# A change to a kernel

A Trainium2 kernel in raw Bass for eight cores. Each change is traced through the code before it is run; then its result is given, and at the end why.

## The inputs

From the reference program:

~~~python
kernel_name = 'mk_recurrent_d1_jaxref_1024_73f9ab'
def setup_inputs(seed: int = 0):
    np.random.seed(seed)
    _w = jnp.asarray
    def _L0_attn_setup():
        import jax, jax.numpy as jnp
        import numpy as np
        BS, L, D, N = (4, 2048, 1024, 16)
        key = jax.random.key(seed)
        ks = jax.random.split(key, 8)
        s = 1.0 / np.sqrt(D)
        x = jax.random.normal(ks[0], (BS, L, D), dtype=jnp.float32)
        W1 = jax.random.uniform(ks[1], (D, D), jnp.float32, -s, s)
        b1 = jax.random.uniform(ks[2], (D,), jnp.float32, -s, s)
        W2 = jax.random.uniform(ks[3], (D, N), jnp.float32, -s, s)
        b2 = jax.random.uniform(ks[4], (N,), jnp.float32, -s, s)
        W3 = jax.random.uniform(ks[5], (D, N), jnp.float32, -s, s)
        b3 = jax.random.uniform(ks[6], (N,), jnp.float32, -s, s)
        A = jax.random.normal(ks[7], (D, N), jnp.float32) * np.sqrt(2.0 / (D + N))
        return {'x': x, 'W1': W1, 'b1': b1, 'W2': W2, 'b2': b2, 'W3': W3, 'b3': b3, 'A': A}
    _L0_attn_in = _L0_attn_setup()
    def _L0_ffn_setup():
        import jax, jax.numpy as jnp
        import numpy as np
        IN_FEATURES = 1024
        ACT_BITS = 4
        def _hadamard(size: int) -> np.ndarray:
            h = np.array([[1.0]], dtype=np.float64)
            while h.shape[0] < size:
                h = np.block([[h, h], [h, -h]])
            return (h / np.sqrt(size)).astype(np.float32)
        def _quantize_activations(x, bits=ACT_BITS):
            pos = 2 ** (bits - 1) - 1
            neg = 2 ** (bits - 1)
            scale = jnp.clip(jnp.max(jnp.abs(jax.lax.stop_gradient(x)), axis=-1, keepdims=True), 1e-05) / pos
            q = jnp.clip(jnp.round(x / scale), -neg, pos) * scale
            return x + jax.lax.stop_gradient(q - x)
        def _ternary_quantize_ste(w):
            scale = jnp.clip(jnp.mean(jnp.abs(jax.lax.stop_gradient(w)), axis=1, keepdims=True), 1e-05)
            n = w / scale
            tern = jnp.where(n > 0.5, 1.0, jnp.where(n < -0.5, -1.0, 0.0))
            q = tern * scale
            return w + jax.lax.stop_gradient(q - w)
        key = jax.random.key(seed)
        k1, k2 = jax.random.split(key)
        x = jax.random.normal(k1, (8, 8192, IN_FEATURES), dtype=jnp.float32)
        bound = 1.0 / np.sqrt(IN_FEATURES)
        weight = jax.random.uniform(k2, (1024, IN_FEATURES), dtype=jnp.float32, minval=-bound, maxval=bound)
        return {'x': x, 'weight': weight}
    _L0_ffn_in = _L0_ffn_setup()
    _d = {
        "L0_attn_x": _L0_attn_in["x"],
        "L0_attn_W1": _L0_attn_in["W1"],
        "L0_attn_b1": _L0_attn_in["b1"],
        "L0_attn_W2": _L0_attn_in["W2"],
        "L0_attn_b2": _L0_attn_in["b2"],
        "L0_attn_W3": _L0_attn_in["W3"],
        "L0_attn_b3": _L0_attn_in["b3"],
        "L0_attn_A": _L0_attn_in["A"],
        "L0_ffn_weight": _L0_ffn_in["weight"],
    }
    _x0 = _d["L0_attn_x"]
    _d["L0_attn_x"] = jax.random.normal(jax.random.fold_in(jax.random.key(seed), 1), (2, 16384, 1024), dtype=_x0.dtype)
    del _x0
    return _d
~~~

## The kernel

This version passes the check below.

~~~python
import numpy as np
import ml_dtypes
from contextlib import ExitStack
import concourse.bass as bass
import concourse.mybir as mybir
from concourse.bass_utils import run_bass_kernel_spmd
F32 = mybir.dt.float32
BF16 = mybir.dt.bfloat16
F16 = mybir.dt.float16
AF = mybir.ActivationFunctionType
ALU = mybir.AluOpType
AX = mybir.AxisListType
NCORES = 8
DM = 1024
TPC = 32768 // NCORES
NT = TPC // 128
KC = 8
F = 2
LAG = 1
C0 = LAG
NX = 12
XL = NX - LAG - 2
NXN = F + 3
NXT = F + 2
NQT = F + LAG + 1
NQD = 4
NP = 4
NS = 8
LT = NT - 1
D_TAIL = NT - 2
TX = 4
TQ = 2
XS = (2, 3)
def _hadamard256_packed():
    h = np.array([[1.0]], dtype=np.float64)
    while h.shape[0] < 256:
        h = np.block([[h, h], [h, -h]])
    h = (h / 32.0).astype(np.float32)
    packed = h.reshape(2, 128, 256).transpose(1, 0, 2).reshape(128, 512)
    return np.ascontiguousarray(np.concatenate([packed, np.eye(128)], axis=1)).astype(np.float16)
def build_nc(nt=NT):
    nc = bass.Bass("TRN2", target_bir_lowering=False)
    x_hbm = nc.dram_tensor("x", [nt * 128, DM], F32, kind="ExternalInput").ap()
    w1_hbm = nc.dram_tensor("w1", [DM, DM], F32, kind="ExternalInput").ap()
    w23_hbm = nc.dram_tensor("w23", [128, KC * 32], F32, kind="ExternalInput").ap()
    b1_hbm = nc.dram_tensor("b1r", [1, DM], F32, kind="ExternalInput").ap()
    b23_hbm = nc.dram_tensor("b23r", [1, 32], F32, kind="ExternalInput").ap()
    wf_hbm = nc.dram_tensor("wf", [DM, DM], F32, kind="ExternalInput").ap()
    h_hbm = nc.dram_tensor("hpk", [128, 640], F16, kind="ExternalInput").ap()
    out_hbm = nc.dram_tensor("out", [nt * 128, DM], F32, kind="ExternalOutput").ap()
    with ExitStack() as es:
        S = lambda n, sh, dt: es.enter_context(nc.sbuf_tensor(n, sh, dt))
        SEM = lambda n: es.enter_context(nc.semaphore(n))
        W1c = [S(f"W1c{i}", [128, DM], BF16) for i in range(KC)]
        ternT = S("ternT", [128, KC * DM], BF16)
        Hs = S("Hs", [128, 640], F16)
        W23s = S("W23s", [128, KC * 32], BF16)
        b1f = S("b1f", [1, DM], F32)
        b23f = S("b23f", [1, 32], F32)
        ones = S("ones", [1, 128], BF16)
        w1r = S("w1r", [128, DM], BF16)
        c160 = S("c160", [128, 1], F32)
        ceps = S("ceps", [128, 1], F32)
        tgt = [S(f"tgt{i}", [128, DM], BF16) for i in range(2)]
        tlt = [S(f"tlt{i}", [128, DM], BF16) for i in range(2)]
        absum = S("absum", [128, KC], F32)
        sw = S("sw", [128, KC], F32)
        nsw = S("nsw", [128, KC], F32)
        swh = S("swh", [128, KC], F32)
        nswh = S("nswh", [128, KC], F32)
        wfx = [S(f"wfx{i}", [128, DM], F32) for i in range(2)]
        xb = [S(f"xb{i}", [128, DM], F32) for i in range(NX)]
        st6 = [S(f"st6_{i}", [128, 12], F32) for i in range(2)]
        mv = [S(f"mv{i}", [128, 2], F32) for i in range(4)]
        lnv = [S(f"lnv{i}", [128, 1], F32) for i in range(2)]
        rs = [S(f"rs{i}", [128, 1], F32) for i in range(4)]
        nm = [S(f"nm{i}", [128, 1], F32) for i in range(4)]
        xn = [S(f"xn{i}", [128, DM], F16) for i in range(NXN)]
        xnT = [S(f"xnT{i}", [128, DM], F16) for i in range(NXT)]
        uv = S("uv", [128, DM], F16)
        wq = [S(f"wq{i}", [128, DM], F16) for i in range(2)]
        mx = S("mx", [128, 1], F32)
        nsa = [S(f"nsa{i}", [128, 1], F32) for i in range(NS)]
        ninv = [S(f"ninv{i}", [128, 1], F32) for i in range(2)]
        cw = S("cw", [128, 16], F32)
        bc = S("bc", [128, 16], F32)
        dot = [S(f"dot{i}", [128, 1], F32) for i in range(2)]
        ncc = [S(f"ncc{i}", [128, 1], F32) for i in range(NS)]
        xqm = [S(f"xqm{i}", [128, DM], BF16) for i in range(2)]
        xqb = [S(f"xqb{i}", [128, DM], BF16) for i in range(2)]
        xqT = [S(f"xqT{i}", [128, DM], BF16) for i in range(NQT)]
        ez = S("ez", [128, DM], F32)
        delta = [S(f"delta{i}", [128, DM], F16) for i in range(2)]
        qd = [S(f"qd{i}", [128, DM], F16) for i in range(NQD)]
        eo = S("eo", [128, DM], F32)
        lo = S("lo", [128, DM], F32)
        sg = [S(f"sg{i}", [128, DM], F16) for i in range(2)]
        p = [S(f"p{i}", [128, DM], F32) for i in range(NP)]
        wfst = [p[0], p[1], p[2], p[3], eo, lo, wfx[0], wfx[1]]
        psZ = es.enter_context(nc.psum_tensor("psZ", [128, DM], F32))
        psH = es.enter_context(nc.psum_tensor("psH", [128, DM], F32))
        psO = [es.enter_context(nc.psum_tensor(f"psO{i}", [128, DM], F32)) for i in range(2)]
        sHS = SEM("sHS"); sW23 = SEM("sW23"); sB1 = SEM("sB1"); sB23 = SEM("sB23")
        sW1 = [SEM(f"sW1_{i}") for i in range(KC)]
        sWF = [SEM(f"sWF_{i}") for i in range(KC)]
        sX = [SEM(f"sX_{i}") for i in range(NX)]
        sXS = {t: SEM(f"sXS_{t}") for t in XS}
        sXNT = [SEM(f"sXNT_{i}") for i in range(NXT)]
        sXQT = [SEM(f"sXQT_{i}") for i in range(NQT)]
        sST = [SEM(f"sST_{i}") for i in range(NP)]
        sSE = [SEM(f"sSE_{i}") for i in range(3)]
        pZ = SEM("pZ"); pO = SEM("pO"); pB = SEM("pB"); pH = SEM("pH"); pT = SEM("pT"); pX = SEM("pX"); pQ = SEM("pQ")
        pR23 = SEM("pR23"); pR1 = SEM("pR1")
        aXN = SEM("aXN"); aLV = SEM("aLV"); aRS = SEM("aRS"); aEZ = SEM("aEZ"); aLZ = SEM("aLZ"); aR1 = SEM("aR1")
        aRD = SEM("aRD"); aEO = SEM("aEO"); aLO = SEM("aLO"); aSG = SEM("aSG"); aAB = SEM("aAB"); aTE = SEM("aTE"); aXT = SEM("aXT"); aQT = SEM("aQT")
        vK = SEM("vK"); vONE = SEM("vONE"); vSR1 = SEM("vSR1"); vSR23 = SEM("vSR23"); vON = SEM("vON"); vCW = SEM("vCW"); vDOT = SEM("vDOT"); vU = SEM("vU"); vW = SEM("vW"); vP = SEM("vP")
        vQ = SEM("vQ"); vQS = SEM("vQS"); vMX = SEM("vMX"); vNS = SEM("vNS"); vNI = SEM("vNI"); vNC = SEM("vNC")
        vST = SEM("vST"); vMV = SEM("vMV"); vNM = SEM("vNM"); vSH = SEM("vSH"); vD = SEM("vD")
        vSW = SEM("vSW"); vTG = SEM("vTG")
        gD = SEM("gD"); gB1 = SEM("gB1"); gB23 = SEM("gB23")
        W23s3 = W23s[:].rearrange("p (c n) -> p c n", c=KC)
        ternT3 = ternT[:].rearrange("p (c n) -> p c n", c=KC)
        T3 = lambda b: b[:].rearrange("p (c n) -> p c n", c=KC)
        def wait_x(eng, t):
            if t in XS:
                eng.wait_ge(sXS[t], 16)
            else:
                eng.wait_ge(sX[t % NX], 16 * len([u for u in range(t % NX, t + 1, NX) if u not in XS]))
        def wait_xnt(eng, t):
            if t < TX:
                eng.wait_ge(aXT, t + 1)
            else:
                eng.wait_ge(sXNT[t % NXT], 16 * len([u for u in range(TX, t + 1) if u % NXT == t % NXT]))
        def wait_xqt(eng, t):
            if t < TQ:
                eng.wait_ge(aQT, t + 1)
            else:
                eng.wait_ge(sXQT[t % NQT], 16 * len([u for u in range(TQ, t + 1) if u % NQT == t % NQT]))
        block = es.enter_context(nc.Block())
        @block.sync
        def _(sp):
            def load(t):
                if t >= NX:
                    if t - NX < D_TAIL:
                        sp.wait_ge(gD, t - NX + 1)
                sp.dma_start(out=xb[t % NX][:], in_=x_hbm[t * 128:(t + 1) * 128, :]).then_inc(sX[t % NX], 16)
            load(0)
            sp.dma_start(out=Hs[:], in_=h_hbm[:]).then_inc(sHS, 16)
            load(1)
            sp.dma_start(out=b23f[:], in_=b23_hbm[:]).then_inc(sB23, 16)
            sp.dma_start(out=b1f[:], in_=b1_hbm[:]).then_inc(sB1, 16)
            for t in range(4, C0 + XL):
                sp.wait_ge(sWF[min(KC - 1, t + 1)], 16)
                load(t)
            for c in range(C0, nt):
                t = c + F + 1
                if TX <= t < nt:
                    sp.wait_ge(aXN, t + 1)
                    if t >= NXT:
                        sp.wait_ge(pZ, t - NXT + 1)
                    sp.dma_start(out=T3(xnT[t % NXT]), in_=T3(xn[t % NXN]),
                                 transpose=True).then_inc(sXNT[t % NXT], 16)
                t = c + F - 1
                if TQ <= t < nt:
                    sp.wait_ge(vSH, t + 1)
                    if t >= NQT:
                        sp.wait_ge(pO, 2 * (t - NQT) + 2)
                    sp.dma_start(out=T3(xqT[t % NQT]), in_=T3(xqb[t % 2]),
                                 transpose=True).then_inc(sXQT[t % NQT], 16)
                if c + XL < nt:
                    load(c + XL)
            sp.wait_ge(vD, 1)
            sp.dma_start(out=out_hbm[D_TAIL * 128:(D_TAIL + 1) * 128, :], in_=p[D_TAIL % NP][:]).then_inc(sSE[0], 16)
            for h in range(2):
                sp.wait_ge(vD, LT - D_TAIL + h + 1)
                sp.dma_start(out=out_hbm[LT * 128:(LT + 1) * 128, h * 512:(h + 1) * 512],
                             in_=p[LT % NP][:, h * 512:(h + 1) * 512]).then_inc(sSE[1 + h], 16)
            for s in sSE:
                sp.wait_ge(s, 16)
        @block.tensor
        def _(pe):
            def z1_first():
                wait_xnt(pe, 0)
                pe.wait_ge(vDOT, 1)
                for ic in range(KC):
                    if ic == 0:
                        pe.wait_ge(gB1, 1)
                    else:
                        pe.wait_ge(vSR1, ic + 1)
                    for h in range(2):
                        last = pe.matmul(psZ[:, h * 512:(h + 1) * 512], xnT[0][:, ic * 128:(ic + 1) * 128],
                                         W1c[ic][:, h * 512:(h + 1) * 512], start=(ic == 0), stop=(ic == KC - 1))
                last.then_inc(pZ, 1)
            def z1(t, h):
                if h == 0:
                    wait_xnt(pe, t)
                else:
                    pe.wait_ge(vDOT, t + 1)
                for ic in range(KC):
                    last = pe.matmul(psZ[:, h * 512:(h + 1) * 512], xnT[t % NXT][:, ic * 128:(ic + 1) * 128],
                                     W1c[ic][:, h * 512:(h + 1) * 512], start=(ic == 0), stop=(ic == KC - 1))
                if h == 1:
                    last.then_inc(pZ, 1)
            def o3(t, h):
                o = psO[t % 2]
                if h == 0:
                    if t == 0:
                        pe.wait_ge(aTE, KC)
                    wait_xqt(pe, t)
                    if t >= 2:
                        pe.wait_ge(vP, t - 1)
                for ic in range(KC):
                    last = pe.matmul(o[:, h * 512:(h + 1) * 512], xqT[t % NQT][:, ic * 128:(ic + 1) * 128],
                                     ternT[:, ic * DM + h * 512:ic * DM + (h + 1) * 512],
                                     start=(ic == 0), stop=(ic == KC - 1))
                last.then_inc(pO, 1)
            def bcm(t):
                wait_xnt(pe, t)
                pe.wait_ge(vON, t + 1)
                if t == 0:
                    pe.wait_ge(gB23, 1)
                    pe.wait_ge(aR1, 1)
                else:
                    pe.wait_ge(aEZ, t)
                for ic in range(KC):
                    last = pe.matmul(psZ[:, 512:544], xnT[t % NXT][:, ic * 128:(ic + 1) * 128],
                                     W23s[:, ic * 32:(ic + 1) * 32], start=(ic == 0), stop=(ic == KC - 1))
                last.then_inc(pB, 1)
            def xh(t):
                pe.wait_ge(vW, t + 1)
                if t >= 1:
                    pe.wait_ge(aRD, t)
                else:
                    pe.wait_ge(vSR23, 1)
                for a in range(4):
                    for k in range(2):
                        last = pe.matmul(psH[:, a * 256:(a + 1) * 256],
                                         wq[t % 2][:, (2 * a + k) * 128:(2 * a + k + 1) * 128],
                                         Hs[:, k * 256:(k + 1) * 256], start=(k == 0), stop=(k == 1))
                last.then_inc(pH, 1)
            def turn(oc, b):
                pe.wait_ge(vTG, 2 * oc + 2)
                for ic in range(KC):
                    sl = slice(ic * 128, (ic + 1) * 128)
                    pe.matmul(psO[b][:, sl], tgt[oc % 2][:, sl], Hs[:, 512:640], start=True, stop=False)
                    last = pe.matmul(psO[b][:, sl], tlt[oc % 2][:, sl], Hs[:, 512:640], start=False, stop=True)
                last.then_inc(pT, 1)
            def turn_x(t, b):
                pe.wait_ge(aXN, t + 1)
                for ic in range(KC):
                    sl = slice(ic * 128, (ic + 1) * 128)
                    last = pe.matmul(psO[b][:, sl], xn[t % NXN][:, sl], Hs[:, 512:640], start=True, stop=True)
                last.then_inc(pX, 1)
            def turn_q(t, b):
                pe.wait_ge(vSH, t + 1)
                for ic in range(KC):
                    sl = slice(ic * 128, (ic + 1) * 128)
                    last = pe.matmul(psO[b][:, sl], xqb[t % 2][:, sl], Hs[:, 512:640], start=True, stop=True)
                last.then_inc(pQ, 1)
            def spread_w23():
                pe.wait_ge(vONE, 1)
                pe.wait_ge(sW23, 16)
                pe.matmul(psH[:, 0:32], ones[:], W23s[0:1, 0:32], start=True, stop=True).then_inc(pR23, 1)
            def spread_w1():
                pe.wait_ge(sW1[0], 16)
                for h in range(2):
                    last = pe.matmul(psZ[:, h * 512:(h + 1) * 512], ones[:], W1c[0][0:1, h * 512:(h + 1) * 512],
                                     start=True, stop=True)
                last.then_inc(pR1, 1)
            spread_w23()
            pe.wait_ge(sHS, 16)
            turn_x(0, 0)
            spread_w1()
            xh(0)
            bcm(0)
            turn_x(1, 1)
            pe.wait_ge(aXT, 1)
            turn(0, 0)
            pe.wait_ge(aXT, 2)
            turn_x(2, 1)
            pe.wait_ge(aTE, 1)
            turn(1, 0)
            xh(1)
            pe.wait_ge(aXT, 3)
            turn(2, 1)
            pe.wait_ge(aTE, 2)
            turn(3, 0)
            pe.wait_ge(aTE, 3)
            turn_q(0, 1)
            pe.wait_ge(aTE, 4)
            turn_q(1, 0)
            z1_first()
            pe.wait_ge(aQT, 1)
            turn(4, 1)
            pe.wait_ge(aQT, 2)
            turn_x(3, 0)
            bcm(1)
            pe.wait_ge(aTE, 5)
            turn(5, 1)
            pe.wait_ge(aXT, 4)
            turn(6, 0)
            pe.wait_ge(aTE, 6)
            turn(7, 1)
            z1(1, 0)
            xh(2)
            z1(1, 1)
            for c in range(C0, nt + LAG):
                if C0 < c < nt:
                    z1(c, 0)
                    z1(c, 1)
                if 0 <= c - LAG < nt:
                    o3(c - LAG, 0)
                if c + 1 < nt:
                    bcm(c + 1)
                if 0 <= c - LAG < nt:
                    o3(c - LAG, 1)
                if c + F < nt:
                    xh(c + F)
        @block.scalar
        def _(ac):
            ac.preload_act_table_set("natural_log_exp_and_others")
            def rstd(t):
                if t == 0:
                    ac.wait_ge(vK, 2)
                ac.wait_ge(vMV, t + 1)
                ac.activation(lnv[t % 2][:], mv[t % 4][:, 1:2], AF.Ln, bias=ceps[:]).then_inc(aLV, 1)
                ac.wait_ge(aLV, t + 1)
                ac.activation(rs[t % 4][:], lnv[t % 2][:], AF.Exp, scale=-0.5).then_inc(aRS, 1)
            def normal(t):
                ac.wait_ge(vNM, t + 1)
                if t >= NXN:
                    ac.wait_ge(vQ, t - NXN + 1)
                ac.activation(xn[t % NXN][:], xb[t % NX][:], AF.Identity,
                              bias=nm[t % 4][:], scale=rs[t % 4][:]).then_inc(aXN, 1)
            def evac_x(t, b):
                ac.wait_ge(pX, t + 1)
                ac.activation(xnT[t % NXT][:], psO[b][:], AF.Copy).then_inc(aXT, 1)
            def evac_q(t, b):
                ac.wait_ge(pQ, t + 1)
                ac.activation(xqT[t % NQT][:], psO[b][:], AF.Copy).then_inc(aQT, 1)
            def evac_w1r():
                ac.wait_ge(pR1, 1)
                ac.activation(w1r[:], psZ[:], AF.Copy).then_inc(aR1, 1)
            def round_q(t):
                ac.wait_ge(vNI, t + 1)
                if t >= 2:
                    ac.wait_ge(vSH, t - 1)
                ac.activation(xqm[t % 2][:], psH[:], AF.Identity, scale=ninv[t % 2][:],
                              bias=c160[:]).then_inc(aRD, 1)
            def exp_z(t):
                ac.wait_ge(pZ, t + 1)
                ac.activation(ez[:], psZ[:], AF.Exp).then_inc(aEZ, 1)
            def softplus(t):
                ac.wait_ge(aEZ, t + 1)
                if t >= 2:
                    ac.wait_ge(vQ, t - 1)
                ac.activation(delta[t % 2][:], ez[:], AF.Ln, bias=1.0).then_inc(aLZ, 1)
            def gate(t):
                ac.wait_ge(pO, 2 * t + 2)
                ac.activation(eo[:], psO[t % 2][:], AF.Exp, scale=nsa[t % NS][:]).then_inc(aEO, 1)
                ac.wait_ge(aEO, t + 1)
                ac.activation(lo[:], eo[:], AF.Ln, bias=1.0).then_inc(aLO, 1)
                ac.wait_ge(aLO, t + 1)
                if t >= 2:
                    ac.wait_ge(vQS, t - 1)
                ac.activation(sg[t % 2][:], lo[:], AF.Exp, scale=-1.0).then_inc(aSG, 1)
            def gate_half(t, h):
                sl = slice(h * 512, (h + 1) * 512)
                ac.wait_ge(pO, 2 * t + h + 1)
                ac.activation(eo[:, sl], psO[t % 2][:, sl], AF.Exp, scale=nsa[t % NS][:]).then_inc(aEO, 1)
                ac.wait_ge(aEO, t + h + 1)
                ac.activation(lo[:, sl], eo[:, sl], AF.Ln, bias=1.0).then_inc(aLO, 1)
                ac.wait_ge(aLO, t + h + 1)
                if h == 0:
                    ac.wait_ge(vQS, t - 1)
                ac.activation(sg[t % 2][:, sl], lo[:, sl], AF.Exp, scale=-1.0).then_inc(aSG, 1)
            def rowabs(oc):
                ac.wait_ge(sWF[oc], 16)
                if oc >= 2:
                    ac.wait_ge(aAB, oc - 1)
                ac.activation(sg[oc % 2][:], wfst[oc][:], AF.Abs, accum_out=absum[:, oc:oc + 1]).then_inc(aAB, 1)
            def evac_t(oc, b):
                ac.wait_ge(pT, oc + 1)
                ac.activation(ternT3[:, :, oc * 128:(oc + 1) * 128], T3(psO[b]),
                              AF.Copy).then_inc(aTE, 1)
            rstd(0)
            normal(0)
            rowabs(0)
            evac_x(0, 0)
            rstd(1)
            evac_w1r()
            rowabs(1)
            rstd(2)
            normal(1)
            rowabs(2)
            normal(2)
            rowabs(3)
            evac_x(1, 1)
            round_q(0)
            rowabs(4)
            evac_t(0, 0)
            evac_x(2, 1)
            evac_t(1, 0)
            evac_t(2, 1)
            round_q(1)
            evac_t(3, 0)
            evac_q(0, 1)
            rowabs(5)
            evac_q(1, 0)
            rowabs(6)
            rstd(3)
            rowabs(7)
            normal(3)
            exp_z(0)
            evac_t(4, 1)
            evac_x(3, 0)
            softplus(0)
            evac_t(5, 1)
            rstd(4)
            evac_t(6, 0)
            evac_t(7, 1)
            for c in range(C0, nt + LAG):
                if c + F - 1 < nt:
                    round_q(c + F - 1)
                if c < nt:
                    exp_z(c)
                if c + F + 1 < nt:
                    normal(c + F + 1)
                if c < nt:
                    softplus(c)
                if c + F + 2 < nt:
                    rstd(c + F + 2)
                if c - LAG == LT:
                    gate_half(LT, 0)
                    gate_half(LT, 1)
                else:
                    gate(c - LAG)
        @block.vector
        def _(dv):
            dv.memset(c160[:], 160.0).then_inc(vK, 1)
            dv.memset(ceps[:], 1e-5).then_inc(vK, 1)
            dv.memset(ones[:], 1.0).then_inc(vONE, 1)
            def stats(t):
                wait_x(dv, t)
                for half in range(2):
                    dv.bn_stats(st6[t % 2][:, 6 * half:6 * half + 6],
                                xb[t % NX][:, 512 * half:512 * half + 512]).then_inc(vST, 1)
            def aggr(t):
                dv.wait_ge(vST, 2 * t + 2)
                dv.bn_aggr(mv[t % 4][:], st6[t % 2][:]).then_inc(vMV, 1)
            def negmean(t):
                dv.wait_ge(aRS, t + 1)
                dv.tensor_scalar(nm[t % 4][:], mv[t % 4][:, 0:1], rs[t % 4][:], -1.0,
                                 ALU.mult, ALU.mult).then_inc(vNM, 1)
            def butterfly(t):
                xT = xnT[t % NXT]
                wait_xnt(dv, t)
                dv.tensor_tensor(uv[:, 0:512], xT[:, 0:512], xT[:, 512:DM], ALU.add).then_inc(vU, 1)
                dv.tensor_tensor(uv[:, 512:DM], xT[:, 0:512], xT[:, 512:DM], ALU.subtract).then_inc(vU, 1)
                u3 = uv[:].rearrange("p (a b n) -> p a b n", a=2, b=2)
                w3 = wq[t % 2][:].rearrange("p (a b n) -> p a b n", a=2, b=2)
                dv.wait_ge(vU, 2 * t + 2)
                if t >= 2:
                    dv.wait_ge(pH, t - 1)
                dv.tensor_tensor(w3[:, :, 0, :], u3[:, :, 0, :], u3[:, :, 1, :], ALU.add)
                dv.tensor_tensor(w3[:, :, 1, :], u3[:, :, 0, :], u3[:, :, 1, :], ALU.subtract).then_inc(vW, 1)
                dv.memset(xnT[t % NXT][0:1, 0:128], 1.0).then_inc(vON, 1)
            def absmax(t):
                dv.wait_ge(pH, t + 1)
                dv.tensor_reduce(mx[:], psH[:], AX.X, ALU.max, apply_absolute_value=True).then_inc(vMX, 1)
                dv.wait_ge(vMX, t + 1)
                dv.tensor_scalar(nsa[t % NS][:], mx[:], 1e-5, -1.0 / 7.0, ALU.max, ALU.mult).then_inc(vNS, 1)
                dv.wait_ge(vNS, t + 1)
                dv.reciprocal(ninv[t % 2][:], nsa[t % NS][:]).then_inc(vNI, 1)
            def shift(t):
                dv.wait_ge(aRD, t + 1)
                if TQ <= t - 2:
                    wait_xqt(dv, t - 2)
                elif t >= 2:
                    dv.wait_ge(pQ, t - 1)
                dv.tensor_scalar(xqb[t % 2][:], xqm[t % 2][:], -160.0, -1.0, ALU.add, ALU.mult).then_inc(vSH, 1)
            def bcdot(t):
                dv.wait_ge(pB, t + 1)
                dv.tensor_copy(cw[:], psZ[:, 528:544]).then_inc(vCW, 1)
                dv.wait_ge(vCW, t + 1)
                dv.scalar_tensor_tensor(bc[:], psZ[:, 512:528], 1.0, cw[:], ALU.mult, ALU.mult,
                                        accum_out=dot[t % 2][:]).then_inc(vDOT, 1)
            def negscale(t):
                dv.wait_ge(vDOT, t + 1)
                dv.tensor_scalar(ncc[t % NS][:], dot[t % 2][:], nsa[t % NS][:], None,
                                 ALU.mult).then_inc(vNC, 1)
            def times_delta(t):
                dv.wait_ge(aLZ, t + 1)
                dv.tensor_tensor(qd[t % NQD][:], xn[t % NXN][:], delta[t % 2][:], ALU.mult).then_inc(vQ, 1)
            def times_gate(t):
                dv.wait_ge(aSG, t + 1)
                dv.wait_ge(vQ, t + 1)
                dv.tensor_tensor(qd[t % NQD][:], qd[t % NQD][:], sg[t % 2][:], ALU.mult).then_inc(vQS, 1)
            def product(t):
                dv.wait_ge(vQS, t + 1)
                dv.wait_ge(vNC, t + 1)
                if t >= NP:
                    dv.wait_ge(sST[t % NP], 16 * (t // NP))
                dv.scalar_tensor_tensor(p[t % NP][:], psO[t % 2][:], ncc[t % NS][:], qd[t % NQD][:],
                                        ALU.mult, ALU.mult).then_inc(vP, 1)
                if t >= D_TAIL:
                    dv.wait_ge(vP, t + 1)
                    dv.tensor_tensor(p[t % NP][:], xb[t % NX][:], p[t % NP][:], ALU.subtract).then_inc(vD, 1)
            def end_half(t, h):
                sl = slice(h * 512, (h + 1) * 512)
                dv.wait_ge(aSG, t + h + 1)
                dv.tensor_tensor(qd[t % NQD][:, sl], qd[t % NQD][:, sl], sg[t % 2][:, sl], ALU.mult).then_inc(vQS, 1)
                dv.wait_ge(vQS, t + h + 1)
                if h == 0:
                    dv.wait_ge(sST[t % NP], 16 * (t // NP))
                dv.scalar_tensor_tensor(p[t % NP][:, sl], psO[t % 2][:, sl], ncc[t % NS][:], qd[t % NQD][:, sl],
                                        ALU.mult, ALU.mult).then_inc(vP, 1)
                dv.wait_ge(vP, t + h + 1)
                dv.tensor_tensor(p[t % NP][:, sl], xb[t % NX][:, sl], p[t % NP][:, sl], ALU.subtract).then_inc(vD, 1)
            def less_row0(ic):
                if ic == 0:
                    dv.wait_ge(aR1, 1)
                dv.wait_ge(sW1[ic], 16)
                dv.tensor_tensor(W1c[ic][:], W1c[ic][:], w1r[:], ALU.subtract).then_inc(vSR1, 1)
            def less_row0_23():
                dv.wait_ge(pR23, 1)
                dv.tensor_tensor(W23s3, W23s3, psH[:, 0:32].unsqueeze(1).broadcast_to([128, KC, 32]),
                                 ALU.subtract).then_inc(vSR23, 1)
            def scales(a, b):
                dv.wait_ge(aAB, b)
                dv.tensor_scalar(swh[:, a:b], absum[:, a:b], 0.5 / DM, 0.5e-5, ALU.mult, ALU.max)
                dv.tensor_scalar(sw[:, a:b], absum[:, a:b], 1.0 / DM, 1e-5, ALU.mult, ALU.max)
                dv.tensor_scalar(nswh[:, a:b], absum[:, a:b], -0.5 / DM, -0.5e-5, ALU.mult, ALU.min)
                dv.tensor_scalar(nsw[:, a:b], absum[:, a:b], -1.0 / DM, -1e-5, ALU.mult, ALU.min).then_inc(vSW, 1)
                dv.wait_ge(vSW, b // 2)
            def prep(oc):
                w = wfst[oc]
                if oc >= 2:
                    dv.wait_ge(pT, oc - 1)
                dv.tensor_scalar(tgt[oc % 2][:], w[:], swh[:, oc:oc + 1], sw[:, oc:oc + 1],
                                 ALU.is_gt, ALU.mult).then_inc(vTG, 1)
                dv.tensor_scalar(tlt[oc % 2][:], w[:], nswh[:, oc:oc + 1], nsw[:, oc:oc + 1],
                                 ALU.is_lt, ALU.mult).then_inc(vTG, 1)
            stats(0)
            aggr(0)
            less_row0_23()
            negmean(0)
            stats(1)
            aggr(1)
            stats(2)
            butterfly(0)
            less_row0(0)
            aggr(2)
            scales(0, 2)
            negmean(1)
            prep(0)
            negmean(2)
            prep(1)
            absmax(0)
            scales(2, 4)
            less_row0(1)
            prep(2)
            less_row0(2)
            butterfly(1)
            less_row0(3)
            prep(3)
            absmax(1)
            less_row0(4)
            shift(0)
            less_row0(5)
            shift(1)
            less_row0(6)
            bcdot(0)
            less_row0(7)
            negscale(0)
            stats(3)
            scales(4, 6)
            aggr(3)
            prep(4)
            negmean(3)
            prep(5)
            scales(6, 8)
            stats(4)
            prep(6)
            aggr(4)
            bcdot(1)
            prep(7)
            stats(5)
            negmean(4)
            aggr(5)
            butterfly(2)
            for c in range(C0, nt + LAG + 1):
                if C0 < c < nt:
                    bcdot(c)
                if c + F - 1 < nt:
                    absmax(c + F - 1)
                if c + F < nt:
                    butterfly(c + F)
                if 0 <= c - 1 < nt:
                    times_delta(c - 1)
                if 0 <= c - 1 - LAG < LT:
                    times_gate(c - 1 - LAG)
                if c + F - 1 < nt:
                    shift(c + F - 1)
                if 0 <= c - 1 - LAG < LT:
                    product(c - 1 - LAG)
                if c - 1 - LAG == LT:
                    end_half(LT, 0)
                    end_half(LT, 1)
                if c + F + 3 < nt:
                    stats(c + F + 3)
                if c < nt:
                    negscale(c)
                if c + F + 3 < nt:
                    aggr(c + F + 3)
                if c + F + 2 < nt:
                    negmean(c + F + 2)
        @block.gpsimd
        def _(g):
            def load_w1(ic):
                g.dma_start(out=W1c[ic][:], in_=w1_hbm[ic * 128:(ic + 1) * 128, :]).then_inc(sW1[ic], 16)
            def load_wf(oc):
                g.dma_start(out=wfst[oc][:], in_=wf_hbm[oc * 128:(oc + 1) * 128, :]).then_inc(sWF[oc], 16)
            g.dma_start(out=W23s[:], in_=w23_hbm[:]).then_inc(sW23, 16)
            load_wf(0)
            g.dma_start(out=xb[2][:], in_=x_hbm[2 * 128:3 * 128, :]).then_inc(sXS[2], 16)
            load_w1(0)
            load_wf(1)
            g.dma_start(out=xb[3][:], in_=x_hbm[3 * 128:4 * 128, :]).then_inc(sXS[3], 16)
            load_wf(2)
            load_wf(3)
            load_wf(4)
            for ic in range(1, KC):
                load_w1(ic)
            for oc in range(5, KC):
                load_wf(oc)
            g.wait_ge(vSR23, 1)
            g.wait_ge(sB23, 16)
            g.tensor_copy(W23s[0:1, 0:32], b23f[:]).then_inc(gB23, 1)
            g.wait_ge(vSR1, 1)
            g.wait_ge(sB1, 16)
            g.tensor_copy(W1c[0][0:1, :], b1f[:]).then_inc(gB1, 1)
            for t in range(D_TAIL):
                g.wait_ge(vP, t + 1)
                g.tensor_tensor(p[t % NP][:], xb[t % NX][:], p[t % NP][:], ALU.subtract).then_inc(gD, 1)
                g.wait_ge(gD, t + 1)
                g.dma_start(out=out_hbm[t * 128:(t + 1) * 128, :], in_=p[t % NP][:]).then_inc(sST[t % NP], 16)
            for s in range(NP):
                g.wait_ge(sST[s], 16 * len(range(s, D_TAIL, NP)))
    return nc
_CACHE = {}
def kernel(L0_attn_x, L0_attn_W1, L0_attn_b1, L0_attn_W2, L0_attn_b2,
           L0_attn_W3, L0_attn_b3, L0_attn_A, L0_ffn_weight):
    del L0_attn_A
    x = np.ascontiguousarray(np.asarray(L0_attn_x, dtype=np.float32).reshape(32768, DM))
    W1 = np.ascontiguousarray(np.asarray(L0_attn_W1, dtype=np.float32))
    W23 = np.concatenate([np.asarray(L0_attn_W2, dtype=np.float32), np.asarray(L0_attn_W3, dtype=np.float32)], axis=1)
    W23 = np.ascontiguousarray(W23.reshape(KC, 128, 32).transpose(1, 0, 2).reshape(128, KC * 32))
    b1r = np.ascontiguousarray(np.asarray(L0_attn_b1, dtype=np.float32).reshape(1, DM))
    b23r = np.ascontiguousarray(np.concatenate(
        [np.asarray(L0_attn_b2, dtype=np.float32), np.asarray(L0_attn_b3, dtype=np.float32)]).reshape(1, 32))
    wf = np.ascontiguousarray(np.asarray(L0_ffn_weight, dtype=np.float32))
    if "nc" not in _CACHE:
        _CACHE["nc"] = build_nc()
        _CACHE["hpk"] = _hadamard256_packed()
    nc = _CACHE["nc"]
    common = dict(w1=W1, w23=W23, b1r=b1r, b23r=b23r, wf=wf, hpk=_CACHE["hpk"])
    in_maps = [dict(common, x=np.ascontiguousarray(x[i * TPC:(i + 1) * TPC])) for i in range(NCORES)]
    res = run_bass_kernel_spmd(nc, in_maps, core_ids=list(range(NCORES)))
    out = np.concatenate([np.asarray(r["out"]) for r in res.results], axis=0)
    return out.reshape(2, 16384, DM)
~~~

## The check

Each version is built for the chip and then run in the instruction-level simulator with its race detector on. The run must end, and the outputs must be finite and agree with the reference within bounds. A version can fail by a data race, a semaphore race, a deadlock, NaN or inf, wrong values, a read of memory that it has not written, or a refusal by the build. The simulator fills memory that was never written with NaN and refuses most reads of bytes that still belong to an earlier tile.

## Change 1, to the kernel above

~~~diff
--- before.py
+++ after.py
@@ -145,8 +145,8 @@
                         sp.wait_ge(gD, t - NX + 1)
                 sp.dma_start(out=xb[t % NX][:], in_=x_hbm[t * 128:(t + 1) * 128, :]).then_inc(sX[t % NX], 16)
             load(0)
+            load(1)
             sp.dma_start(out=Hs[:], in_=h_hbm[:]).then_inc(sHS, 16)
-            load(1)
             sp.dma_start(out=b23f[:], in_=b23_hbm[:]).then_inc(sB23, 16)
             sp.dma_start(out=b1f[:], in_=b1_hbm[:]).then_inc(sB1, 16)
             for t in range(4, C0 + XL):
@@ -206,6 +206,7 @@
                 if h == 0:
                     if t == 0:
                         pe.wait_ge(aTE, KC)
+                        pe.wait_ge(aXT, TX)
                     wait_xqt(pe, t)
                     if t >= 2:
                         pe.wait_ge(vP, t - 1)
@@ -219,7 +220,6 @@
                 pe.wait_ge(vON, t + 1)
                 if t == 0:
                     pe.wait_ge(gB23, 1)
-                    pe.wait_ge(aR1, 1)
                 else:
                     pe.wait_ge(aEZ, t)
                 for ic in range(KC):
@@ -230,8 +230,6 @@
                 pe.wait_ge(vW, t + 1)
                 if t >= 1:
                     pe.wait_ge(aRD, t)
-                else:
-                    pe.wait_ge(vSR23, 1)
                 for a in range(4):
                     for k in range(2):
                         last = pe.matmul(psH[:, a * 256:(a + 1) * 256],
@@ -258,64 +256,68 @@
                     last = pe.matmul(psO[b][:, sl], xqb[t % 2][:, sl], Hs[:, 512:640], start=True, stop=True)
                 last.then_inc(pQ, 1)
             def spread_w23():
+                pe.wait_ge(sW23, 16)
+                pe.wait_ge(aR1, 1)
+                pe.matmul(psZ[:, 0:32], ones[:], W23s[0:1, 0:32], start=True, stop=True).then_inc(pR23, 1)
+            def spread_w1():
                 pe.wait_ge(vONE, 1)
-                pe.wait_ge(sW23, 16)
-                pe.matmul(psH[:, 0:32], ones[:], W23s[0:1, 0:32], start=True, stop=True).then_inc(pR23, 1)
-            def spread_w1():
                 pe.wait_ge(sW1[0], 16)
                 for h in range(2):
                     last = pe.matmul(psZ[:, h * 512:(h + 1) * 512], ones[:], W1c[0][0:1, h * 512:(h + 1) * 512],
                                      start=True, stop=True)
                 last.then_inc(pR1, 1)
-            spread_w23()
             pe.wait_ge(sHS, 16)
             turn_x(0, 0)
             spread_w1()
+            spread_w23()
             xh(0)
+            turn_x(1, 1)
             bcm(0)
-            turn_x(1, 1)
             pe.wait_ge(aXT, 1)
-            turn(0, 0)
+            turn_x(2, 0)
             pe.wait_ge(aXT, 2)
-            turn_x(2, 1)
+            turn(0, 1)
             pe.wait_ge(aTE, 1)
-            turn(1, 0)
+            turn(1, 1)
             xh(1)
             pe.wait_ge(aXT, 3)
-            turn(2, 1)
+            turn(2, 0)
             pe.wait_ge(aTE, 2)
-            turn(3, 0)
+            turn(3, 1)
             pe.wait_ge(aTE, 3)
-            turn_q(0, 1)
+            turn_q(0, 0)
+            z1_first()
             pe.wait_ge(aTE, 4)
-            turn_q(1, 0)
-            z1_first()
+            turn_q(1, 1)
             pe.wait_ge(aQT, 1)
-            turn(4, 1)
+            turn(4, 0)
+            xh(2)
             pe.wait_ge(aQT, 2)
-            turn_x(3, 0)
+            turn(5, 1)
             bcm(1)
             pe.wait_ge(aTE, 5)
-            turn(5, 1)
-            pe.wait_ge(aXT, 4)
             turn(6, 0)
             pe.wait_ge(aTE, 6)
             turn(7, 1)
+            pe.wait_ge(aTE, 7)
+            turn_x(3, 0)
             z1(1, 0)
-            xh(2)
             z1(1, 1)
             for c in range(C0, nt + LAG):
-                if C0 < c < nt:
+                if C0 < c < LT - 1:
                     z1(c, 0)
                     z1(c, 1)
-                if 0 <= c - LAG < nt:
-                    o3(c - LAG, 0)
-                if c + 1 < nt:
+                o3(c - LAG, 0)
+                if c + 1 < LT:
                     bcm(c + 1)
-                if 0 <= c - LAG < nt:
-                    o3(c - LAG, 1)
+                elif c == LT:
+                    bcm(LT)
+                o3(c - LAG, 1)
                 if c + F < nt:
                     xh(c + F)
+                if LT - 1 <= c < nt:
+                    z1(c, 0)
+                    z1(c, 1)
         @block.scalar
         def _(ac):
             ac.preload_act_table_set("natural_log_exp_and_others")
@@ -384,44 +386,46 @@
                 ac.activation(ternT3[:, :, oc * 128:(oc + 1) * 128], T3(psO[b]),
                               AF.Copy).then_inc(aTE, 1)
             rstd(0)
+            rowabs(0)
             normal(0)
-            rowabs(0)
+            rstd(1)
+            rstd(2)
             evac_x(0, 0)
-            rstd(1)
             evac_w1r()
             rowabs(1)
-            rstd(2)
             normal(1)
+            normal(2)
             rowabs(2)
-            normal(2)
+            evac_x(1, 1)
             rowabs(3)
-            evac_x(1, 1)
             round_q(0)
+            evac_t(0, 1)
             rowabs(4)
-            evac_t(0, 0)
-            evac_x(2, 1)
-            evac_t(1, 0)
-            evac_t(2, 1)
+            evac_x(2, 0)
+            evac_t(1, 1)
+            evac_t(2, 0)
+            evac_t(3, 1)
+            evac_q(0, 0)
+            rowabs(5)
             round_q(1)
-            evac_t(3, 0)
-            evac_q(0, 1)
-            rowabs(5)
-            evac_q(1, 0)
             rowabs(6)
+            rowabs(7)
+            exp_z(0)
+            evac_q(1, 1)
+            softplus(0)
+            evac_t(4, 0)
             rstd(3)
-            rowabs(7)
+            evac_t(5, 1)
             normal(3)
-            exp_z(0)
-            evac_t(4, 1)
-            evac_x(3, 0)
-            softplus(0)
-            evac_t(5, 1)
-            rstd(4)
             evac_t(6, 0)
             evac_t(7, 1)
+            rstd(4)
+            evac_x(3, 0)
             for c in range(C0, nt + LAG):
                 if c + F - 1 < nt:
                     round_q(c + F - 1)
+                if LT - 1 <= c < nt:
+                    gate(c - LAG)
                 if c < nt:
                     exp_z(c)
                 if c + F + 1 < nt:
@@ -433,7 +437,7 @@
                 if c - LAG == LT:
                     gate_half(LT, 0)
                     gate_half(LT, 1)
-                else:
+                elif c < LT - 1:
                     gate(c - LAG)
         @block.vector
         def _(dv):
@@ -509,6 +513,7 @@
             def end_half(t, h):
                 sl = slice(h * 512, (h + 1) * 512)
                 dv.wait_ge(aSG, t + h + 1)
+                dv.wait_ge(vQ, t + 1)
                 dv.tensor_tensor(qd[t % NQD][:, sl], qd[t % NQD][:, sl], sg[t % 2][:, sl], ALU.mult).then_inc(vQS, 1)
                 dv.wait_ge(vQS, t + h + 1)
                 if h == 0:
@@ -524,7 +529,7 @@
                 dv.tensor_tensor(W1c[ic][:], W1c[ic][:], w1r[:], ALU.subtract).then_inc(vSR1, 1)
             def less_row0_23():
                 dv.wait_ge(pR23, 1)
-                dv.tensor_tensor(W23s3, W23s3, psH[:, 0:32].unsqueeze(1).broadcast_to([128, KC, 32]),
+                dv.tensor_tensor(W23s3, W23s3, psZ[:, 0:32].unsqueeze(1).broadcast_to([128, KC, 32]),
                                  ALU.subtract).then_inc(vSR23, 1)
             def scales(a, b):
                 dv.wait_ge(aAB, b)
@@ -543,60 +548,60 @@
                                  ALU.is_lt, ALU.mult).then_inc(vTG, 1)
             stats(0)
             aggr(0)
-            less_row0_23()
             negmean(0)
             stats(1)
             aggr(1)
             stats(2)
+            aggr(2)
+            negmean(1)
+            negmean(2)
             butterfly(0)
+            less_row0_23()
+            scales(0, 2)
             less_row0(0)
-            aggr(2)
-            scales(0, 2)
-            negmean(1)
             prep(0)
-            negmean(2)
+            absmax(0)
             prep(1)
-            absmax(0)
+            bcdot(0)
+            less_row0(1)
+            butterfly(1)
+            less_row0(2)
             scales(2, 4)
-            less_row0(1)
+            less_row0(3)
             prep(2)
-            less_row0(2)
-            butterfly(1)
-            less_row0(3)
+            less_row0(4)
             prep(3)
+            less_row0(5)
+            shift(0)
+            less_row0(6)
+            negscale(0)
+            less_row0(7)
             absmax(1)
-            less_row0(4)
-            shift(0)
-            less_row0(5)
+            butterfly(2)
+            scales(4, 6)
             shift(1)
-            less_row0(6)
-            bcdot(0)
-            less_row0(7)
-            negscale(0)
+            prep(4)
             stats(3)
-            scales(4, 6)
+            scales(6, 8)
+            prep(5)
             aggr(3)
-            prep(4)
+            prep(6)
             negmean(3)
-            prep(5)
-            scales(6, 8)
+            prep(7)
+            bcdot(1)
             stats(4)
-            prep(6)
             aggr(4)
-            bcdot(1)
-            prep(7)
             stats(5)
+            aggr(5)
             negmean(4)
-            aggr(5)
-            butterfly(2)
             for c in range(C0, nt + LAG + 1):
-                if C0 < c < nt:
+                if C0 < c < LT:
                     bcdot(c)
                 if c + F - 1 < nt:
                     absmax(c + F - 1)
                 if c + F < nt:
                     butterfly(c + F)
-                if 0 <= c - 1 < nt:
+                if 0 <= c - 1 < LT - 1:
                     times_delta(c - 1)
                 if 0 <= c - 1 - LAG < LT:
                     times_gate(c - 1 - LAG)
@@ -604,6 +609,10 @@
                     shift(c + F - 1)
                 if 0 <= c - 1 - LAG < LT:
                     product(c - 1 - LAG)
+                if c == LT:
+                    bcdot(c)
+                if LT - 1 <= c - 1 < nt:
+                    times_delta(c - 1)
                 if c - 1 - LAG == LT:
                     end_half(LT, 0)
                     end_half(LT, 1)
@@ -621,19 +630,22 @@
                 g.dma_start(out=W1c[ic][:], in_=w1_hbm[ic * 128:(ic + 1) * 128, :]).then_inc(sW1[ic], 16)
             def load_wf(oc):
                 g.dma_start(out=wfst[oc][:], in_=wf_hbm[oc * 128:(oc + 1) * 128, :]).then_inc(sWF[oc], 16)
-            g.dma_start(out=W23s[:], in_=w23_hbm[:]).then_inc(sW23, 16)
+            def load_xs(t):
+                g.dma_start(out=xb[t][:], in_=x_hbm[t * 128:(t + 1) * 128, :]).then_inc(sXS[t], 16)
             load_wf(0)
-            g.dma_start(out=xb[2][:], in_=x_hbm[2 * 128:3 * 128, :]).then_inc(sXS[2], 16)
+            load_xs(2)
             load_w1(0)
             load_wf(1)
-            g.dma_start(out=xb[3][:], in_=x_hbm[3 * 128:4 * 128, :]).then_inc(sXS[3], 16)
+            g.dma_start(out=W23s[:], in_=w23_hbm[:]).then_inc(sW23, 16)
+            load_xs(3)
             load_wf(2)
             load_wf(3)
             load_wf(4)
             for ic in range(1, KC):
                 load_w1(ic)
-            for oc in range(5, KC):
-                load_wf(oc)
+            load_wf(5)
+            load_wf(6)
+            load_wf(7)
             g.wait_ge(vSR23, 1)
             g.wait_ge(sB23, 16)
             g.tensor_copy(W23s[0:1, 0:32], b23f[:]).then_inc(gB23, 1)
~~~

### Trace

1. The hunks, in order.
 - SP: `load(1)` moves ahead of the `Hs` load.
 - `o3(0,0)` gains `pe.wait_ge(aXT, TX)`.
 - `bcm(0)` loses its `aR1` wait, and `xh(0)` loses its `vSR23` wait.
 - `spread_w23` writes `psZ[:, 0:32]` instead of psH and waits on `sW23` and `aR1`. `vONE` moves into `spread_w1`.
 - The PE prologue is reordered with new psO indices, and the tail moves z1(30) and z1(31) behind o3 and bcm.
 - ACT: the prologue is reordered, and gate(29) and gate(30) move ahead of exp_z.
 - DVE: `end_half` gains a `vQ` wait, `less_row0_23` reads psZ, the prologue is reordered, and late bcdot and times_delta move.
 - Pool: `W23s` is loaded later, and `load_xs` is a helper.

2. SP loads. sX[0], sX[1] and sHS are separate semaphores, and each still counts the same DMAs. `load_xs(2)` and `load_xs(3)` write xb[2] and xb[3] with sXS[2] and sXS[3], matching `wait_x`. The W23s load still precedes its reader through `sW23`, 16. This closes.

3. Does psZ collide between the two spreads? `spread_w1` fills both psZ banks and raises pR1. `evac_w1r` reads them and raises aR1. `spread_w23` waits for `aR1` and then writes bank 0 columns 0..31. `ones` was waited for through `vONE` in `spread_w1`, earlier on the same queue. `less_row0_23` waits for `pR23`. PE's next psZ write is `bcm(0)`, in bank 1 (columns 512..543). It waits for `gB23`, which Pool raises after `vSR23`, so the DVE read is over. That chain also contains aR1, so the removed wait is implied. The in-place update of W23s row 0 follows pR23, after PE read it.

4. Does `xh(0)` need `vSR23`? It protected psH while the DVE read it; psH is now first written by xh(0). Its operands are covered by `vW` and by the earlier `sHS` wait. No dependency is lost.

5. psO slots in the prologue, each writer against the previous reader:
 - psO0: turn_x(0); turn_x(2) after aXT 1; turn(2) after aXT 3; turn_q(0) after aTE 3; turn(4) after aQT 1; turn(6) after aTE 5; turn_x(3) after aTE 7; o3(0) after aXT 4.
 - psO1: turn_x(1); turn(0) after aXT 2; turn(1) after aTE 1; turn(3) after aTE 2; turn_q(1) after aTE 4; turn(5) after aQT 2; turn(7) after aTE 6; o3(1) after aTE 8, taken at o3(0).

 The evac calls use matching indices: evac_x 0,1,0,0; evac_t 1,1,0,1,0,1,0,1; evac_q 0,1. The ACT order raises aTE in oc order and aXT in t order. Without the new `aXT, TX` wait, o3(0) would race evac_x(3); the line is present. The Trainium skill's PSUM page makes any two engines in one bank and quadrant a collision, and every handover here has a wait.

6. Does the prologue deadlock? Following DVE:
 - negmean(1) and negmean(2) need aRS 3. ACT has rstd(1) and rstd(2) directly after normal(0), which needs only vNM 1; vMV 3 precedes on DVE.
 - butterfly(0) needs evac_x(0), which needs turn_x(0).
 - less_row0_23 needs pR23, met by sW1[0], evac_w1r and sW23.
 - scales(0,2) needs rowabs(1), just after evac_w1r.
 - absmax(0) needs xh(0).
 - bcdot(0) needs turn_x(1) (normal(1), vNM 2 done) and gB23 (Pool has only issued DMAs before).
 - butterfly(1) needs evac_x(1), behind rowabs(2).
 - scales(2,4) needs rowabs(3).
 - prep(2) needs turn(0), behind turn_x(2) with aXN 3.
 - prep(3) needs pT 2, so evac_t(0), behind round_q(0); vNI 1 is done.

7. The second half continues. absmax(1) needs xh(1): vW 2 and aRD 1. butterfly(2) needs evac_x(2). scales(4,6) needs rowabs(5), behind evac_t(3) (vTG 8 done) and evac_q(0) (vSH 1 done). shift(1) needs round_q(1), next on ACT. prep(4) needs pT 3. scales(6,8) needs rowabs(7). prep(5) needs pT 4. prep(6) needs turn(4), behind z1_first (vSR1 8, vDOT 1, gB1) and turn_q(1) (vSH 2); all are done. negmean(3) needs rstd(3), behind evac_t(4). prep(7) needs turn(5), behind xh(2) with vW 3 and aRD 2. bcdot(1) needs bcm(1), with aEZ 1. negmean(4) needs rstd(4), behind evac_t(7), where vTG 16 and vMV 5 are done. No cycle.

8. Reused staging. prep(4) reads eo and prep(5) reads lo; gate(0) overwrites them only after pO 2, which follows aTE 8. xh(2) overwrites psH after aRD 2; absmax(1) precedes round_q(1) through vNI 2. shift(2) overwrites xqb[0] after pQ 1. z1(1,0) rewrites psZ bank 0 after the aEZ 1 wait in bcm(1), and z1(1,1) waits for vDOT 2.

9. Middle trip, c=15: PE issues z1(15), o3(14,0), bcm(16), o3(14,1), xh(17); ACT issues gate(14) last; DVE has bcdot(15) first and times_delta(14). This is the old order.

10. Tail on PE. c=29: z1(29), o3(28), bcm(30), xh(31). c=30: o3(29), then z1(30). c=31: o3(30,0), bcm(31), o3(30,1), z1(31). c=32: o3(31). Each tile occurs once. z1(30,0) follows the aEZ 30 wait in bcm(30). bcm(31) waits for aEZ 31, so exp_z(30) has read bank 1, and z1(31,0) follows it.

11. Tail on ACT and DVE. ACT c=30: round_q(31), gate(29), exp_z(30), softplus(30). c=31: gate(30), exp_z(31), softplus(31). c=32: the halves. DVE c=30: bcdot(30), absmax(31), times_delta(29), times_gate(28), shift(31), product(28), negscale(30). c=31: times_gate(29), product(29), bcdot(31), times_delta(30), negscale(31). c=32: times_gate(30), product(30), times_delta(31). c=33: both end halves. vQ, vDOT and vQS still rise in tile order.

12. Can the tail lock? gate(29) needs o3(29), whose vP 28 comes from DVE c=29. z1(30,1) needs bcdot(30), first at DVE c=30, fed by bcm(30). bcdot(31) needs bcm(31), which needs exp_z(30) and o3(30,0) with vP 29 from DVE c=30. softplus(31) needs vQ 30, done at c=30. gate(30) needs vQS 29, done at c=30. end_half's `vQ` 32 is met at c=32. For tile 31, sST[3] reaches 112 after seven stores, and `16 * (31 // 4)` is 112. All are reachable.

13. Forecast: no fault found. The riskiest new access is `spread_w23` in psZ bank 0, closed by `pe.wait_ge(aR1, 1)` before it and by `gB23` behind `vSR23` after it. Operands and arithmetic are unchanged, so a pass is expected.

Verdict before the run: it passes the check (chance of passing: 90 in 100).

### Result

The version passed the check. It also gave the right result on a Trainium2 chip.

## Why change 1 passed

A near version failed with a data race:

~~~text
PsumBankConflict: PSUM bank conflict (core 0): Activation READ(psO0) and the earlier PE WRITE(psO0) both use PSUM bank 4, partitions 0-31, and nothing orders them: the earlier instruction is PE instruction #257 and engine Activation is only synchronized with PE instructions through #235.
Prior Instruction I-600 :  PE Matmult out=[dt.float32@psO0_set:[[1024, 128], [1, 512]]] in=[dt.bfloat16@ternT_set+5120:[[8192, 128], [1, 512]], dt.bfloat16@xqT0_set+640:[[1024, 128], [1, 128]]] start_tensor_calc=False stop_tensor_calc=False tile_size=(128, 128) tile_position=(0, 0) 
[cut]
~~~

From that version to this one:

~~~diff
--- before.py
+++ after.py
@@ -207,4 +207,5 @@
                     if t == 0:
                         pe.wait_ge(aTE, KC)
+                        pe.wait_ge(aXT, TX)
                     wait_xqt(pe, t)
                     if t >= 2:
@@ -513,4 +514,5 @@
                 sl = slice(h * 512, (h + 1) * 512)
                 dv.wait_ge(aSG, t + h + 1)
+                dv.wait_ge(vQ, t + 1)
                 dv.tensor_tensor(qd[t % NQD][:, sl], qd[t % NQD][:, sl], sg[t % 2][:, sl], ALU.mult).then_inc(vQS, 1)
                 dv.wait_ge(vQS, t + h + 1)
~~~

The easiest break is the handover of psO0 from the start-up to the main loop. The last start-up writer of psO0 is now `turn_x(3, 0)`, read by `evac_x(3, 0)`, the last ACT start-up item, after `evac_t(7, 1)`. So `pe.wait_ge(aTE, KC)` does not cover that read, and z1(1) touches only psZ. `o3(0, 0)` is safe by `pe.wait_ge(aXT, TX)`: evac_x(3) raises aXT to 4.

The near version lacks that line, and its message fits exactly. The other line that it lacks, `dv.wait_ge(vQ, t + 1)` in `end_half`, orders qd on DVE and no access to psO0. Counting PE matmuls from `turn_x(0, 0)`, the eighth of turn_x(3) is the 235th, the number ACT is synchronized through by `pX`. z1(1) takes 236 to 251, so the 257th is the sixth of `o3(0, 0)`, ic = 5, matching offsets 5120 and 640. The printed part of the message does not name the reader, but the code does: evac_x(3) is the first ACT instruction that waits for the 235th, and the next ACT read of psO0, gate(0), waits for pO 2.

The passing kernel before the change wrote turn_x(3) earlier and had `pe.wait_ge(aXT, 4)` before `turn(6, 0)`, which the change removes. The rule comes from the message, and the Trainium skill's PSUM page says the same: two engines on one bank and quadrant at once collide. The psZ spreads stay ordered by `pe.wait_ge(aR1, 1)` and gB23 behind vSR23.

The trace in hindsight. The forecast was right. Step 5 decided it: it listed every psO writer against its previous reader and said that without `aXT, TX` "o3(0) would race evac_x(3)", the pair that the near version's message shows. Step 13 called psZ bank 0 the riskiest access, while the printed failure lies in psO0; both handovers are closed in the code. Steps 6, 7 and 12 are borne out as to deadlock by a run that ended. Recounted, the waits, slots and tail trips agree with the code.

To carry over. When a start-up reorder changes which work last uses a PSUM buffer before the main loop, check that the loop's first writer waits for that last reader's own semaphore, or for a later count that implies it, because a wait on another count of the same engine may be met earlier.
